# A change to a kernel

A Trainium2 kernel in raw Bass. Each change is traced through the code before it is run; then its result is given, and at the end why.

## The inputs

From the reference program:

~~~python
kernel_name = 'mk_lm_tower_d1_tok_ids256_r4_76e77f'
~~~

The reference program's inputs, by name, type and shape:

~~~text
x: int32 [32, 256]
L0_tok_emb: float32 [64, 128]
L0_tok_pos: float32 [8, 128]
L0_tok_lw1: float32 [128, 256]
L0_tok_lb1: float32 [256]
L0_tok_lw2: float32 [256, 128]
L0_tok_lb2: float32 [128]
L0_tok_lln_g: float32 [128]
L0_tok_lln_b: float32 [128]
L0_tok_pool_w: float32 [128, 128]
L0_tok_pool_b: float32 [128]
L0_tok_msg_w1: float32 [256, 128]
L0_tok_msg_b1: float32 [128]
L0_tok_msg_w2: float32 [128, 128]
L0_tok_msg_b2: float32 [128]
L0_tok_upd_w1: float32 [256, 128]
L0_tok_upd_b1: float32 [128]
L0_tok_upd_w2: float32 [128, 128]
L0_tok_upd_b2: float32 [128]
L0_tok_mln_g: float32 [128]
L0_tok_mln_b: float32 [128]
L0_tok_bc_w: float32 [128, 128]
L0_tok_bc_b: float32 [128]
L0_tok_fln_g: float32 [128]
L0_tok_fln_b: float32 [128]
L0_tok_head_w: float32 [128, 64]
L0_attn_w_qkv: float32 [64, 192]
L0_attn_w_proj: float32 [64, 64]
L0_attn_b_proj: float32 [64]
L0_attn_slopes: float32 [8]
L0_ffn_Wr: float32 [64, 8]
L0_ffn_W1s: float32 [64, 256]
L0_ffn_b1s: float32 [256]
L0_ffn_W2s: float32 [256, 64]
L0_ffn_b2s: float32 [64]
L0_ffn_W1p: float32 [8, 64, 256]
L0_ffn_b1p: float32 [8, 256]
L0_ffn_W2p: float32 [8, 256, 64]
L0_ffn_b2p: float32 [8, 64]
~~~

## The kernel

This version passes the check below. Parts that the changes do not touch are left out, as marked.

~~~python
from contextlib import ExitStack
import concourse.bass as bass
from concourse import mybir
from concourse.alu_op_type import AluOpType as ALU
ACT = mybir.ActivationFunctionType
F32 = mybir.dt.float32
F16 = mybir.dt.float16
BF16 = mybir.dt.bfloat16
I32 = mybir.dt.int32
AX_X = mybir.AxisListType.X
P = 128
VOCAB, POS, DT, ROUNDS, WIN = 64, 8, 128, 3, 4
NB, SEQ = 32, 256
CPB = SEQ // POS
NCHUNK = NB * CPB
HALF = NCHUNK // 2
HB = HALF // CPB
# ... lines 18 to 23 left out
WARM = 8
# ... lines 25 to 27 left out
NQ = NCHUNK // P
QT = P * POS
TAB = DT + D
TABP = TAB + DT
C_ID, C_CEN, C_DIFF, C_CAUS, C_II, C_BLK = 0, 128, 256, 384, 512, 576
C_THR, C_LOW, C_COL, C_INV, C_NEGC, C_END = 640, 648, 712, 720, 752, 880
# ... lines 34 to 38 left out
class Steps:
    def __init__(self, eng, sem):
        self.eng, self.sem, self.origin, self.k = eng, sem, 0, 0
    def step(self, ins):
        ins.then_inc(self.sem, 1)
        self.k += 1
    def settle(self):
        self.eng.wait_ge(self.sem, self.origin + self.k)
# ... lines 47 to 51 left out
        assert self.k == self.per, ("steps in the loop's body", self.k)
        self.origin, self.k = self.start + times * self.per, 0
def build(nc, ids, emb, pos, consts, towerw, towerb, updb2, attnw, bproj, slopes, w1, b1, w2, b2, out):
    mask_rows = nc.dram_tensor("mask_rows", [NQ, E * POS, P], F32).ap()
    out_v = out.rearrange("b (j c) d -> (b j) (c d)", c=POS)
    with ExitStack() as ctx:
        def sb(name, shape, dt=F32):
# ... lines 59 to 64 stand in the diff
        identh = sb("identh", [P, P], F16)
        pair_sum = sb("pair_sum", [P, D], F16)
        tw = sb("tw", [P, T_END])
        tb = sb("tb", [P, B_END])
        updb2_bc = sb("updb2_bc", [P, DT])
        bproj_bc = sb("bproj_bc", [P, D])
        slope_bc = sb("slope_bc", [P, H])
# ... lines 72 to 83 left out
        slab2 = sb("slab2", [P, POS * NCHUNK // 2])
        onehot = slab2[:, :].bitcast(BF16).rearrange("p (c n) -> p c n", c=POS)
        embt = sb("embt", [P, DT])
        postab = sb("postab", [P, 4, DT])
        htab = sb("htab", [P, 4, DT])
        table = sb("table", [P, POS, TABP], BF16)
        table3 = sb("table3", [P, POS, TABP], BF16)
        bcparts = sb("bcparts", [P, 3, NQ, TAB], BF16)
        rt = sb("rt", [P, TAB])
        bx = sb("bx", [P, TAB])
# ... lines 94 to 96 left out
        hT = sb("hT", [P, 2, HALF])
        slab = sb("slab", [P, 10240])
        w1_raw = slab[:, 10240 - NT1 * P:10240]
        pre = slab[:, 0:2 * (WIN + 1) * HALF].rearrange("p (f d n) -> p f d n", f=2, d=WIN + 1)
        slab3 = sb("slab3", [P, 12 * HALF])
        def part3(k, n, dt=F32):
            x = slab3[:, k * HALF:(k + n) * HALF]
            return x if dt is F32 else x.bitcast(dt)
        lnT, g1 = part3(0, 1), part3(1, 2).rearrange("p (f n) -> p f n", f=2)
        xt = part3(3, 1).rearrange("p (t n) -> p t n", t=4)
        locd = part3(4, 2).rearrange("p (c k v) -> p c k v", c=POS, k=2)
        locdb = part3(6, 2).rearrange("p (c k v) -> p c k v", c=POS, k=2)
        tab_top = sb("tab_top", [P, 2, TABP], BF16)
        tab_rest = slab[:, 6 * NCHUNK:6 * NCHUNK + 2 * TABP].rearrange("p (k n) -> p k n", k=2)
        a_sb = part3(8, 2).rearrange("p (f n) -> p f n", f=2)
        msum = part3(10, 2).rearrange("p (f n) -> p f n", f=2)
# ... lines 113 to 119 stand in the diff
        gring = slab[:, 0:GR * QT].rearrange("p (s n) -> p s n", s=GR)
        mb = slab[:, GR * QT:GR * QT + 4 * QT].rearrange("p (s n) -> p s n", s=4)
        h_res = sb("h_res", [P, NQ * POS * D])
        xs1 = sb("xs1", [P, QT], F16)
        xs2 = sb("xs2", [P, NQ * QT], F16)
        u_sb = part3(3, 1).rearrange("p (c n) -> p c n", c=POS)
# ... lines 126 to 129 left out
        q32 = slab[:, 4 * QT:5 * QT].bitcast(F16).rearrange("p (g n) -> p g n", g=2)
        k32 = slab[:, 5 * QT:6 * QT].bitcast(F16).rearrange("p (g n) -> p g n", g=2)
# ... lines 132 to 137 left out
        probs = slab[:, 0:4 * QT].rearrange("p (s j n) -> p s j n", s=2, j=4)
# ... lines 139 to 142 left out
        st = {n: sb(f"st_{n}", [P, POS, 6]) for n in ("t", "u", "f", "a", "c")}
        stx = {n: sb(f"stx_{n}", [P, 6, POS]) for n in ("t", "u", "f", "a", "c")}
        rstd = {n: sb(f"rstd_{n}", [P, POS]) for n in ("t", "u", "f", "a", "c")}
# ... lines 146 to 162 left out
        def s(name):
            if name not in SEMS:
                SEMS[name] = ctx.enter_context(nc.semaphore(name))
            return SEMS[name]
        block = ctx.enter_context(nc.Block())
        @block.sync
        def _(sp):
# ... lines 170 to 175 left out
            for k in range(4):
                if k >= 3:
                    sp.wait_ge(s("onehot_ready"), k - 2)
                sp.dma_start(ids_stage[:, k % 3, :],
                             ids[2 * k * NCHUNK:2 * (k + 1) * NCHUNK].partition_broadcast(P)
# ... lines 181 to 188 left out
            with sp.Fori(0, NQ) as q:
                sp.wait_ge(s("mT_ready"), q + 1)
                sp.dma_start(mask_rows[bass.ds(q, 1)].rearrange("q r p -> (q r) p"), mT[:, :]
                             ).then_inc(s("m_stored"), 16)
            def load_masks(q, free):
                sp.wait_ge(s("m_stored"), q * 16 + 16)
                for pr in range(E // 2):
                    if free is not None:
                        sp.wait_ge(s("m_used"), free + pr)
                    for k in range(2):
                        e = 2 * pr + k
                        sp.dma_start(
                            mb[64 * k:64 * k + 64, pr:pr + 1, :],
                            mask_rows[bass.ds(q, 1), e * POS:(e + 1) * POS, :].rearrange("q r p -> q (r p)")
# ... lines 203 to 209 left out
        def _(pe):
            def mm(o, lhsT, rhs, start=True, stop=True):
                return nc.tensor.matmul(o, lhsT, rhs, start=start, stop=stop, skip_group_check=True)
# ... lines 213 to 232 left out
            mm(PS[:, 4, 128:128 + D], tw[:, T_BCT:T_BCT + P], rt[:, DT:TAB]).then_inc(s("bx_mm"), 1)
            pe.wait_ge(s("locb_ready"), 1)
            pe.wait_ge(s("bx_ready"), 1)
            for c in range(POS + 2):
                bank = 5 + c % 3
                if c < POS:
                    if c >= 3:
                        pe.wait_ge(s("tab_mid"), c - 2)
                    mm(PS[:, bank, 0:TAB], locdb[:, c, :, :], rt[:, :])
                    mm(PS[:, bank, TAB:TABP], locd[:, c, :, :], tw[:, T_PW:T_PW + P]).then_inc(s("tab_mm"), 1)
                if c >= 2:
                    b = c - 2
                    if b % 2 == 0:
                        pe.wait_ge(s("onehot_ready"), b // 2 + 1)
                    pe.wait_ge(s("tab_ready"), b + 1)
                    for f in range(2):
                        oh = onehot[:, b, f * HALF:(f + 1) * HALF]
                        mm(PS[:, 4 * f, :], table[:, b, TAB:TABP], oh, start=b == 0, stop=False)
# ... lines 251 to 256 stand in the diff
                mm(PS[:, 4 * f, :], tw[:, T_MA:T_MA + P], hT[:, f, :]).then_inc(s(f"t_ab{f}"), 1)
            def keep_warm(bank, n):
                for _ in range(n):
                    mm(PS[:, bank, :], identb[:, :], onehot[:, 0, 0:HALF])
            t_first(0, 1)
            pe.wait_ge(s("top_ready"), 1)
            pe.wait_ge(s("ld_rows"), 32)
            for w in range(2 * ROUNDS + 1):
                x, y, rx, ry = w % 2, (w + 1) % 2, w // 2, (w - 1) // 2
                if w >= 1:
                    pe.wait_ge(s(f"t_gu{y}"), ry + 1)
# ... lines 268 to 270 left out
                    i.then_inc(s(f"t_r{y}"), 1)
                if w < 2 * ROUNDS:
                    if w == 1:
                        pe.wait_ge(s("h_ready1"), 1)
                    mm(PS[:, 4 * x + 3, :], tw[:, T_UA:T_UA + P], hT[:, x, :], start=True, stop=False)
                    pe.wait_ge(s(f"t_a{x}"), rx + 1)
                    mm(PS[:, 4 * x, :], top_row[:, :],
# ... lines 278 to 284 stand in the diff
                        i = nc.tensor.transpose(PS[:, 4 * y + 1, t * P:(t + 1) * P], rtok[y][:, t, :], ident)
                    i.then_inc(s(f"t_T{y}"), 1)
                if w + 1 < 2 * ROUNDS:
                    t_first(y, (w + 1) // 2 + 1)
# ... lines 289 to 317 stand in the diff
                for c in range(POS):
                    i = nc.tensor.transpose(psT16[:, c * P:(c + 1) * P], xhl[:, c, :], identh[:, :])
                i.then_inc(s("a_T"), 1)
            def c_transposes(q):
                pe.wait_ge(s("c_lo"), q + 1)
                pe.wait_ge(s("c_hi"), q + 1)
# ... lines 324 to 326 left out
            def c_router(q):
                pe.wait_ge(s("xs2_ready"), q + 1)
                for c in range(POS):
                    x = xs2[:, bass.ds(q * QT + c * P, P)]
# ... lines 331 to 337 left out
            def b_queries_keys(q, uses):
                for u in uses:
# ... lines 340 to 342 left out
                    elif not isinstance(q, int) or q > 0:
# ... lines 344 to 348 left out
            def b_values(q):
                pe.wait_ge(s("a_ucopy"), q * 4 + 8 if not isinstance(q, int) else min(q * 4 + 8, 4 * NQ))
                for n in range(8):
                    o = PS[:, BANK_Q, n * D:(n + 1) * D]
# ... lines 353 to 356 left out
                for b in range(4):
                    o = PS[:, BANK_A, b * D:(b + 1) * D]
# ... lines 359 to 366 left out
            def b_state(q):
                pe.wait_ge(s("ktok_ready"), q + 1)
                pe.wait_ge(s("vdec_ready"), q + 1)
                for b in range(4):
                    i = mm(PS[0:D, BANK_A, 256 + b * D:256 + (b + 1) * D], ktok[:, b, :], vdec[:, b, :])
                i.then_inc(s("kv_mm"), 1)
            def b_scores(q, n):
                b = n // 2
                for j in (2 * (n % 2), 2 * (n % 2) + 1):
                    if not isinstance(q, int) or 16 * q + 4 * b + j - 3 > 0:
# ... lines 377 to 407 left out
            def quad(q, has_n, has_a, has_c):
                pe.wait_ge(s("qk_split"), q * 8 + 8)
                for n in range(8):
# ... lines 411 to 418 left out
                    if n == 1 and has_a:
                        a_rows(q + 2, 0, ("sbd_ready", q + 1))
                        a_rows(q + 2, 1, ("vdec_ready", q + 1))
# ... lines 422 to 429 left out
                    if n in (3, 4) and has_a:
                        a_rows(q + 2, n - 1, None)
# ... lines 432 to 439 left out
                    b_values(q + 1)
                if has_c:
                    pe.wait_ge(s("r_log"), q)
                    c_mask_transpose(q - 1)
                b_project(q)
                if has_n:
# ... lines 446 to 458 stand in the diff
            b_queries_keys(0, range(8))
            b_values(0)
            b_chunk_queries(0)
            quad(0, True, True, False)
            with pe.Fori(1, NQ - 2) as q:
                quad(q, True, True, True)
# ... lines 465 to 467 left out
            def l1(q, t):
                if not isinstance(q, int) or q > 0 or t >= 2:
                    pe.wait_ge(s("gelu_done"), q * NT1 + t - 1)
                for w, first in ((w1_hi, True), (w1_lo, False)):
                    for half in range(2):
                        i = mm(PS[:, 2 * (t % 2) + half, :], w[:, t, :],
                               xs2[:, bass.ds(q * QT + half * 512, 512)], start=first, stop=not first)
                i.then_inc(s("l1_done"), 1)
            def l2(q, u):
# ... lines 477 to 479 left out
                banks = BANK_Q - 2 * (unit % 2)
                if first:
                    need = {0: 0, 1: -1, 2: 1, 3: 2, 4: 3}[unit]
                    if not isinstance(q, int) or 5 * q + need > 0:
                        pe.wait_ge(s("y_used"), q * 5 + need)
                    if unit == 2 and (not isinstance(q, int) or q > 0):
# ... lines 486 to 492 left out
            def fold(q):
                pe.wait_ge(s("ylo_ready"), q + 1)
                for c in range(POS):
                    o = PS[:, BANK_Q, c * D:(c + 1) * D]
# ... lines 497 to 499 left out
            def ffn(q, has_fold, has_next):
                for u in range(NT1 // 2):
# ... lines 502 to 504 left out
                    elif has_next:
# ... lines 506 to 543 left out
        def _(act):
            def a(o, i, f=ACT.Identity, **kw):
                return nc.scalar.activation(o, i, f, **kw)
            act.dma_start(cst[:, :], consts).then_inc(s("ld_cst"), 16)
            act.dma_start(slope_bc[:, :], slopes.partition_broadcast(P)).then_inc(s("ld_slope"), 16)
            act.dma_start(slope_col[:, :], bass.AP(tensor=slopes.tensor, offset=slopes.offset,
# ... lines 550 to 557 left out
            a(kdec[:, :], slope_row[:, :, :], ACT.Exp, scale=cst[:, C_COL + 4:C_COL + 5]).then_inc(s("kdec_ready"), 1)
# ... lines 559 to 566 left out
            a(locd[:, :, :, :], PS[:, 3, :].rearrange("p (c o v) -> p c o v", o=1, v=VOCAB)
              .broadcast_to([P, POS, 2, VOCAB]), bias=tb[:, B_L2:B_L2 + 1]).then_inc(s("loc_ready"), 1)
            act.wait_ge(s("ghc"), 1)
            a(rt[:, DT:TAB], PS[:, 4, 0:D]).then_inc(s("rt_ready"), 1)
# ... lines 571 to 574 left out
            a(bx[:, DT:TAB], PS[:, 4, 128:128 + D]).then_inc(s("bx_ready"), 1)
            for c in range(POS):
                act.wait_ge(s("tab_mm"), c + 1)
                if c >= 2:
                    act.wait_ge(s("tab_mid"), c - 1)
                a(tab_top[:, c % 2, :], PS[:, 5 + c % 3, 0:TABP], ACT.Copy).then_inc(s("tab_hi"), 1)
            for f in range(2):
# ... lines 582 to 590 stand in the diff
                if w >= 1:
                    act.wait_ge(s(f"t_u{y}"), ry + 1)
                    a(gu_sb[:, y, :], PS[:, 4 * y + 3, :], ACT.Gelu, bias=updb1_all[:, :]).then_inc(s(f"t_gu{y}"), 1)
                if w < 2 * ROUNDS:
                    for d in range(WIN + 1):
# ... lines 596 to 616 stand in the diff
                    act.wait_ge(s("a_T"), q)
                a(xhl[:, :, 0:D], xn[:, :, :], ACT.Copy).then_inc(s("a_hi"), 1)
            def a_evacuate(q):
                act.wait_ge(s("a_T"), q + 1)
                if not isinstance(q, int) or q > 0:
                    act.wait_ge(s("qc_mm"), q)
                    act.wait_ge(s("ktok_mm"), q)
                a(xs1[:, :].rearrange("p (n c) -> p c n", c=POS), psT16.rearrange("p (c n) -> p c n", c=POS),
                  ACT.Copy).then_inc(s("xs1_ready"), 1)
            def c_high(q):
                act.wait_ge(s("c_xn"), q + 1)
                if not isinstance(q, int) or q > 0:
                    act.wait_ge(s("c_T"), q)
                a(xhl2[:, :, 0:D], xn2[:, :, :], ACT.Copy).then_inc(s("c_hi"), 1)
            def c_evacuate(q):
                act.wait_ge(s("c_T"), q + 1)
                a(xs2[:, bass.ds(q * QT, QT)], psT16, ACT.Copy).then_inc(s("xs2_ready"), 1)
# ... lines 634 to 636 left out
            def c_mask_copy(q):
                act.wait_ge(s("m_T"), q + 1)
                if not isinstance(q, int) or q > 0:
                    act.wait_ge(s("m_stored"), q * 16)
                a(mT[:, :], PS[0:D, BANK_T, 0:P], ACT.Copy).then_inc(s("mT_ready"), 1)
            def b_high(q, uses):
                for u in uses:
                    act.wait_ge(s("qk_mm"), q * 8 + u + 1)
                    if not isinstance(q, int) or q > 0 or u >= 4:
                        act.wait_ge(s("qk_split"), q * 8 + u - 3)
                    a(qk_hi[:, u % 4, :], PS[:, u % 4, :], ACT.Copy).then_inc(s("qk_hi_ready"), 1)
            def b_value_copies(q):
                act.wait_ge(s("v_mm"), q + 1)
                if not isinstance(q, int) or q > 0:
                    act.wait_ge(s("pv_done"), q * 4)
                pv = PS[:, BANK_Q, :].rearrange("p (n g j d) -> p n g j d", n=8, g=2, j=4)
                for g in range(2):
                    a(vx[:, :, g, :].rearrange("p n (j w) -> p n j w", w=40)[:, :, :, 0:DH], pv[:, :, g, :, :],
                      ACT.Copy).then_inc(s("vx_ready"), 1)
                act.wait_ge(s("ktok_mm"), q + 1)
                a(ktok[:, :, :], PS[:, BANK_A, 0:4 * D].rearrange("p (b n) -> p b n", b=4), ACT.Copy
                  ).then_inc(s("ktok_ready"), 1)
            def b_output_high(q):
                act.wait_ge(s("pv_done"), q * 4 + 4)
                if not isinstance(q, int) or q > 0:
                    act.wait_ge(s("proj_mm"), q)
                for k in range(2):
                    a(ostk[0:D, :].rearrange("p (b a n) -> p b a n", b=4, a=2)[:, :, k, :],
                      PS[64 * k:64 * k + 64, BANK_O, :].rearrange("p (b n) -> p b n", b=4), ACT.Copy
                      ).then_inc(s("ohi_ready"), 1)
            def quad(q, has_n, has_a, has_c):
                for n in range(8):
# ... lines 669 to 674 left out
                    if n == 2 and has_a:
                        a_copies(q + 2, (0,))
                    if n == 3 and has_a:
                        a_copies(q + 2, (1,))
                    if n == 3 and has_c:
                        c_evacuate(q - 1)
                    if n in (4, 5) and has_a:
                        a_copies(q + 2, (n - 2,))
                    if n == 5 and has_c:
                        c_exp(q - 1)
                if has_n:
                    b_high(q + 1, (0, 1, 2, 3))
                b_output_high(q)
                if has_n:
                    b_high(q + 1, (4, 5, 6, 7))
                if has_c:
# ... lines 691 to 697 stand in the diff
            b_high(0, range(8))
            b_value_copies(0)
            quad(0, True, True, False)
            with act.Fori(1, NQ - 2) as q:
                quad(q, True, True, True)
            quad(NQ - 2, True, False, True)
            quad(NQ - 1, False, False, True)
            def y_high(q):
                act.wait_ge(s("y_acc"), q + 1)
                if not isinstance(q, int) or q > 0:
                    act.wait_ge(s("f_mm"), q)
                a(y_hi[:, :], yacc[:, :], ACT.Copy).then_inc(s("yhi_ready"), 1)
            def store(q):
                act.wait_ge(s("f_used"), q + 1)
                act.dma_start(out_v[bass.ds(q * P, P), :], obuf[:, :]).then_inc(s("out_done"), 16)
            def gelu(q, t):
                act.wait_ge(s("l1_done"), q * NT1 + t + 1)
                if not isinstance(q, int) or 9 * q + t // 2 - 2 > 0:
# ... lines 716 to 742 left out
        def _(dve):
            v = nc.vector
            ch = Steps(dve, s("dve_step"))
            tt = v.tensor_tensor
            def stats_tail(n, key, width):
                e, x = st[key], stx[key]
                ch.step(tt(x[:, 0, 0:n], e[:, 0:n, 1], e[:, 0:n, 4], ALU.subtract))
                ch.step(tt(x[:, 1, 0:n], e[:, 0:n, 2], e[:, 0:n, 5], ALU.add))
                ch.step(tt(x[:, 2, 0:n], e[:, 0:n, 1], e[:, 0:n, 4], ALU.add))
                ch.settle()
                ch.step(tt(x[:, 3, 0:n], x[:, 0, 0:n], x[:, 0, 0:n], ALU.mult))
                ch.step(v.tensor_scalar(x[:, 5, 0:n], x[:, 2, 0:n], 0.5, None, ALU.mult))
                ch.settle()
                ch.step(v.scalar_tensor_tensor(x[:, 0, 0:n], x[:, 3, 0:n], width / 4.0, x[:, 1, 0:n],
                                               ALU.mult, ALU.add))
                ch.settle()
                v.tensor_scalar(x[:, 4, 0:n], x[:, 0, 0:n], 1.0 / width, EPS, ALU.mult, ALU.add
                                ).then_inc(s("stats_" + key), 1)
            dve.wait_ge(s("ld_cst"), 16)
            v.tensor_copy(identb[:, :], ident).then_inc(s("identb_ready"), 1)
            v.tensor_copy(identh[:, :], ident).then_inc(s("identb_ready"), 1)
            dve.wait_ge(s("ld_slope"), 32)
            v.tensor_copy(slope_row[:, :, :], slope_bc[:, :].rearrange("p (h o) -> p h o", o=1)
                          .broadcast_to([P, H, DH])).then_inc(s("slope_ready"), 1)
            v.tensor_scalar(neg_slope[:, :], slope_bc[:, :], -1.0, None, ALU.mult).then_inc(s("slope_ready"), 1)
            v.tensor_copy(rt[:, 0:DT], ident).then_inc(s("rt_id"), 1)
            v.tensor_copy(pair_sum[:, :], cst[:, C_II:C_II + D]).then_inc(s("zero_ready"), 1)
            dve.wait_ge(s("ld_emb"), 64)
            for k in range(4):
                tt(htab[:, k, :], embt[:, :], postab[:, k, :], ALU.add).then_inc(s("htab_ready"), 1)
            dve.wait_ge(s("htab_ready"), 4)
            for k in range(4):
                ch.step(v.bn_stats(st["t"][:, k, :], htab[:, k, :]))
            ch.settle()
            stats_tail(4, "t", DT)
            dve.wait_ge(s("rstd_t"), 1)
            for k in range(4):
                v.tensor_scalar(xt[:, k, :], htab[:, k, :], stx["t"][:, 5, k:k + 1], rstd["t"][:, k:k + 1],
                                ALU.subtract, ALU.mult).then_inc(s("xt_ready"), 1)
            dve.wait_ge(s("ld_tow"), 32)
            ch.step(v.tensor_copy(fb_bc[:, :], tb[:, B_FB:B_FB + 1].broadcast_to([P, P])))
            ch.step(v.tensor_copy(bx[:, 0:DT], tw[:, T_BC:T_BC + DT]))
            ch.settle()
            v.tensor_scalar(gh[:, :], tw[:, T_HW:T_HW + D], tb[:, B_FG:B_FG + 1], None, ALU.mult
                            ).then_inc(s("gh_ready"), 1)
            for k in range(4):
# ... lines 789 to 793 left out
                v.tensor_scalar(onehot[:, 2 * k:2 * k + 2, :], ids_stage[:, k % 3, :],
                                cst[:, C_COL:C_COL + 1], None, ALU.is_equal).then_inc(s("onehot_ready"), 1)
            for c in range(POS):
                dve.wait_ge(s("tab_hi"), c + 1)
                top, acc = tab_top[:, c % 2, :], PS[:, 5 + c % 3, 0:TABP]
                ch.step(v.scalar_tensor_tensor(table[:, c, :], top, cst[:, C_COL + 3:C_COL + 4], acc,
                                               ALU.mult, ALU.add))
                if c >= 2:
                    dve.wait_ge(s("tab_ready"), c - 1)
                tt(tab_rest[:, c % 2, :], acc, top, ALU.subtract).then_inc(s("tab_mid"), 1)
            dve.wait_ge(s("decay_raw"), 8)
            tt(decay[:, :, :, :].rearrange("p j g c -> p (j g) c"), decay[:, :, :, :].rearrange("p j g c -> p (j g) c"),
               cst[:, C_CAUS:C_CAUS + CH].rearrange("p (o c) -> p o c", o=1).broadcast_to([P, H, CH]), ALU.mult
               ).then_inc(s("decay_ready"), 1)
            dve.wait_ge(s("dec_raw"), 1)
            v.tensor_scalar(dec[:, :], dec[:, :], DH ** -0.5 / SW ** 2, None, ALU.mult).then_inc(s("decay_ready"), 1)
            inv = cst[:, C_INV:C_INV + CPB].rearrange("p (o n) -> p o n", o=1).broadcast_to([P, HB, CPB])
            def seqs(x):
                return x.rearrange("p (b n) -> p b n", b=HB)
            for f in range(2):
                for d in range(1, WIN + 1):
                    ch.step(v.memset(seqs(pre[:, f, d, :])[:, :, 0:d], 0.0))
            def messages(f, r, lags):
                for d in lags:
                    if d == 0:
                        dve.wait_ge(s(f"t_a{f}"), r + 1)
                    tt(seqs(pre[:, f, d, :])[:, :, d:CPB], seqs(PS[:, 4 * f + 1, :])[:, :, 0:CPB - d],
                       seqs(a_sb[:, f, :])[:, :, d:CPB], ALU.add).then_inc(s(f"t_pre{f}"), 1)
            def message_sum(f, r):
                dve.wait_ge(s(f"t_g{f}"), 5 * r + 2)
                ch.step(tt(msum[:, f, :], pre[:, f, 0, :], pre[:, f, 1, :], ALU.add))
                for d in range(2, WIN + 1):
                    dve.wait_ge(s(f"t_g{f}"), 5 * r + d + 1)
                    ch.settle()
                    i = tt(msum[:, f, :], msum[:, f, :], pre[:, f, d, :], ALU.add)
# ... lines 829 to 876 stand in the diff
                    i.then_inc(s("a_stat"), 1)
                if pairs[-1] == 3:
                    dve.wait_ge(s("a_stat"), q * 4 + 4)
# ... lines 880 to 885 stand in the diff
                    ch.step(v.bn_stats(st["a"][:, c, :], h_res[:, bass.ds(q * POS * D + c * D, D)]))
                ch.settle()
                stats_tail(8, "a", D)
            def c_stats(q):
                if not isinstance(q, int) or q >= 0:
                    dve.wait_ge(s("h2_done"), q + 1)
                for c in (1, 2, 3, 4, 5, 6, 7, 0):
                    ch.step(v.bn_stats(st["c"][:, c, :], h_res[:, bass.ds(q * POS * D + c * D, D)]))
                ch.settle()
                stats_tail(8, "c", D)
            def c_logits(q):
                dve.wait_ge(s("r_mm"), q + 1)
                ps = PS[:, BANK_T, 0:POS * E].rearrange("p (c e) -> p c e", c=POS)
                ch.step(v.tensor_reduce(rmax[:, 0, :], ps, op=ALU.max, axis=AX_X))
                ch.settle()
                tt(rlog[:, :, :], ps, bc_d(rmax[:, 0, :], E), ALU.subtract).then_inc(s("r_log"), 1)
            def c_top2(q):
                dve.wait_ge(s("r_exp"), q + 1)
                ch.step(v.tensor_reduce(rmax[:, 1, :], rexp[:, :, :], op=ALU.add, axis=AX_X))
                ch.settle()
                ch.step(v.reciprocal(rmax[:, 2, :], rmax[:, 1, :]))
                ch.settle()
                ch.step(tt(rw[:, :, :], rexp[:, :, :], bc_d(rmax[:, 2, :], E), ALU.mult))
                ch.settle()
                wj = rw[:, :, :].rearrange("p c (o j) -> p c o j", o=1).broadcast_to([P, POS, E, E])
                we = rw[:, :, :].rearrange("p c (e o) -> p c e o", o=1).broadcast_to([P, POS, E, E])
                tt(rge[:, :, :, :], wj, we, ALU.is_ge).then_inc(s("r_ge"), 1)
            def c_top2_rest(q):
                dve.wait_ge(s("r_df"), q + 1)
                ch.step(v.tensor_reduce(rank[:, :, :], rdf[:, :, :, :], op=ALU.add, axis=AX_X))
                ch.settle()
                thr = cst[:, C_THR:C_THR + E].rearrange("p (o n) -> p o n", o=1).broadcast_to([P, POS, E])
                ch.step(tt(rank[:, :, :], rank[:, :, :], thr, ALU.is_lt))
                ch.settle()
                ch.step(tt(rw[:, :, :], rw[:, :, :], rank[:, :, :], ALU.mult))
                ch.settle()
                ch.step(v.tensor_reduce(rmax[:, 1, :], rw[:, :, :], op=ALU.add, axis=AX_X))
                ch.settle()
                ch.step(v.reciprocal(rmax[:, 3, :], rmax[:, 1, :]))
                ch.settle()
                if not isinstance(q, int) or q > 0:
                    dve.wait_ge(s("m_T"), q)
                tt(mtok[:, 0:POS * E].rearrange("p (e c) -> p c e", e=E), rw[:, :, :], bc_d(rmax[:, 3, :], E),
                   ALU.mult).then_inc(s("m_ready"), 1)
            def b_split(q, uses):
                for u in uses:
                    dst, g, half = (q32, k32)[u // 4], u // 2 % 2, u % 2
                    dve.wait_ge(s("qk_hi_ready"), q * 8 + u + 1)
                    if u == 0 and (not isinstance(q, int) or q > 0):
                        dve.wait_ge(s("scores"), q * 16)
                    v.scalar_tensor_tensor(
                        dst[:, g, half * 512:(half + 1) * 512], qk_hi[:, u % 4, :],
                        cst[:, C_COL + 1 + u // 4:C_COL + 2 + u // 4], PS[:, u % 4, :], ALU.mult, ALU.add
                    ).then_inc(s("qk_split"), 1)
            def b_decayed_values(q):
                dve.wait_ge(s("vx_ready"), q * 2 + 2)
                if not isinstance(q, int) or q > 0:
                    dve.wait_ge(s("kv_mm"), q)
                pv = PS[:, BANK_Q, :].rearrange("p (b a n) -> p b a n", b=4, a=2)[:, :, 0, :]
                tt(vdec[:, :, :], pv, kdec[:, :].rearrange("p (o n) -> p o n", o=1).broadcast_to([P, 4, D]),
                   ALU.mult).then_inc(s("vdec_ready"), 1)
            def b_decayed_queries(q):
                dve.wait_ge(s("qc_mm"), q + 1)
                if not isinstance(q, int) or q > 0:
                    dve.wait_ge(s("pv_done"), q * 4)
                tt(qdec[0:D, :, :], PS[0:D, BANK_T, :].rearrange("p (b n) -> p b n", b=4),
                   dec[:, :].rearrange("p (o n) -> p o n", o=1).broadcast_to([D, 4, CH]), ALU.mult
                   ).then_inc(s("qdec_ready"), 1)
            def b_masked_state(q):
                dve.wait_ge(s("kv_mm"), q + 1)
                tt(sbd[0:D, :, :], PS[0:D, BANK_A, 256:512].rearrange("p (b n) -> p b n", b=4),
                   cst[0:D, C_BLK:C_BLK + D].rearrange("p (o n) -> p o n", o=1).broadcast_to([D, 4, D]), ALU.mult
                   ).then_inc(s("sbd_ready"), 1)
            def b_mask(q, n):
                b = n // 2
                for j in (2 * (n % 2), 2 * (n % 2) + 1):
                    dve.wait_ge(s("scores"), q * 16 + 4 * b + j + 1)
                    if j == 0 and (not isinstance(q, int) or 4 * q + b - 1 > 0):
                        dve.wait_ge(s("pv_done"), q * 4 + b - 1)
                    tt(probs[:, b % 2, j, :].rearrange("p (a n) -> p a n", a=2),
                       PS[:, j, :].rearrange("p (a n) -> p a n", a=2),
                       decay[:, j, :, :].rearrange("p (o g) c -> p o (g c)", o=1).broadcast_to([P, 2, 2 * CH]),
                       ALU.mult).then_inc(s("mask_done"), 1)
            def b_output_low(q):
                for k in range(2):
# ... lines 971 to 973 left out
                    tt(lo, PS[64 * k:64 * k + 64, BANK_O, :].rearrange("p (b n) -> p b n", b=4), hi, ALU.subtract
                       ).then_inc(s("olo_ready"), 1)
            def b_residual(q):
                hq = h_res[:, bass.ds(q * POS * D, POS * D)]
                dve.wait_ge(s("proj_mm"), q + 1)
                dve.wait_ge(s("h_bias"), q + 1)
                v.scalar_tensor_tensor(hq, PS[:, BANK_O, :], SW ** -2, hq, ALU.mult, ALU.add
                                       ).then_inc(s("h2_done"), 1)
            def quad(q, has_n, has_a, has_c):
                for n in range(8):
# ... lines 984 to 988 left out
                    if n in (2, 3, 4, 5) and has_a:
                        a_stats(q + 2, (n - 2,))
# ... lines 991 to 998 left out
                if has_c:
                    c_top2_rest(q - 1)
                b_output_low(q)
                if has_n:
                    b_split(q + 1, (4, 5, 6, 7))
                    b_decayed_values(q + 1)
# ... lines 1005 to 1011 stand in the diff
            dve.wait_ge(s("decay_ready"), 2)
            b_split(0, range(8))
            b_decayed_values(0)
            b_decayed_queries(0)
            a_hidden_stats(1)
            quad(0, True, True, False)
# ... lines 1018 to 1027 left out
            def use_unit(q, unit):
                acc = PS[:, BANK_Q - 2 * (unit % 2):BANK_Q + 2 - 2 * (unit % 2), :]
                dve.wait_ge(s("l2_done"), q * 9 + 2 * unit + 1)
                y2 = yacc[:, :].rearrange("p (k n) -> p k n", k=2)
                if unit == 0:
                    if not isinstance(q, int) or q > 0:
# ... lines 1034 to 1038 left out
                v.scalar_tensor_tensor(ytmp[:, :].rearrange("p (k n) -> p k n", k=2), acc, b2_sb[:, unit:unit + 1],
                                       mb[:, pr, :].rearrange("p (k n) -> p k n", k=2), ALU.add, ALU.mult
                                       ).then_inc(s("y_used"), 1)
                dve.wait_ge(s("y_used"), q * 5 + unit + 1)
                tt(yacc[:, :], yacc[:, :], ytmp[:, :], ALU.add).then_inc(s("m_used"), 1)
                dve.wait_ge(s("m_used"), q * 4 + unit)
            def y_low(q):
                dve.wait_ge(s("yhi_ready"), q + 1)
                if not isinstance(q, int) or q > 0:
                    dve.wait_ge(s("f_mm"), q)
                tt(y_lo[:, :], yacc[:, :], y_hi[:, :], ALU.subtract).then_inc(s("ylo_ready"), 1)
            def finish(q):
                dve.wait_ge(s("f_mm"), q + 1)
                if not isinstance(q, int) or q > 0:
                    dve.wait_ge(s("out_done"), q * 16)
                tt(obuf[:, :], PS[:, BANK_Q, :], h_res[:, bass.ds(q * POS * D, POS * D)], ALU.add).then_inc(s("f_used"), 1)
# ... lines 1055 to 1070 left out
        def _(pool):
# ... lines 1072 to 1075 left out
            g.memset(table3[:, :, :], 0.0).then_inc(s("table3_zero"), 1)
            pool.wait_ge(s("table3_zero"), 1)
            def power(key, count, n=POS):
                pool.wait_ge(s("stats_" + key), count)
                g.tensor_tensor(rstd[key][:, 0:n], stx[key][:, 4, 0:n], minus_half[:, 0:n], ALU.pow
                                ).then_inc(s("rstd_" + key), 1)
            power("t", 1, 4)
            def split(raw, hi, lo, ready):
                chp.step(g.tensor_scalar(raw, raw, SW, 0.0, ALU.mult, ALU.add))
                chp.settle()
                chp.step(g.tensor_copy(hi, raw))
                chp.settle()
                g.tensor_tensor(lo, raw, hi, ALU.subtract).then_inc(s(ready), 1)
# ... lines 1089 to 1091 left out
            chp.step(g.memset(top_row[:, :], 0.0))
            chp.settle()
# ... lines 1094 to 1097 left out
            for c in range(POS):
                pool.wait_ge(s("tab_mid"), c + 1)
                g.tensor_tensor(table3[64:128, c, :], tab_rest[64:128, c % 2, :], table[64:128, c, :], ALU.subtract
# ... lines 1101 to 1107 left out
            for r in range(ROUNDS):
                power("t", r + 2, 4)
                power("u", r + 1, 4)
            def bc_d(x, width):
                return x.rearrange("p (c o) -> p c o", o=1).broadcast_to([P, POS, width])
            def bc_row(x):
                return x.rearrange("p (o n) -> p o n", o=1).broadcast_to([P, POS, D])
            def h_rows(q):
                return h_res[:, bass.ds(q * POS * D, POS * D)].rearrange("p (c n) -> p c n", c=POS)
            def a_hidden(q):
                power("f", q + 1)
                pool.wait_ge(s("rstd_f"), q + 1)
                pool.wait_ge(s("a_ucopy"), q * 4 + 4)
                g.tensor_tensor(xn[:, :, :], u_sb[:, :, :], bc_d(rstd["f"][:, :], D), ALU.mult
                                ).then_inc(s("a_u_used"), 1)
                pool.wait_ge(s("a_u_used"), q + 1)
                g.tensor_tensor(h_rows(q), xn[:, :, :], bc_row(hb[:, :]), ALU.add).then_inc(s("a_h"), 1)
            def normalize(q, key, x, x_hl):
                power(key, q + 1)
                chp.step(g.tensor_tensor(x[:, :, :], h_rows(q), bc_d(stx[key][:, 5, :], D), ALU.subtract))
                chp.settle()
                pool.wait_ge(s("rstd_" + key), q + 1)
                g.tensor_tensor(x[:, :, :], x[:, :, :], bc_d(rstd[key][:, :], D), ALU.mult
                                ).then_inc(s(key + "_xn"), 1)
                if key == "a":
                    g.tensor_tensor(h_rows(q), h_rows(q), bc_row(bproj_bc[:, :]), ALU.add).then_inc(s("h_bias"), 1)
                pool.wait_ge(s(key + "_xn"), q + 1)
                pool.wait_ge(s(key + "_hi"), q + 1)
                g.tensor_tensor(x_hl[:, :, D:2 * D], x[:, :, :], x_hl[:, :, 0:D], ALU.subtract
                                ).then_inc(s(key + "_lo"), 1)
            def c_ranks(q):
                low = cst[:, C_LOW:C_LOW + E * E].rearrange("p (o n) -> p o n", o=1).broadcast_to([P, POS, E * E])
                flat = rge[:, :, :, :].rearrange("p c e j -> p c (e j)")
                pool.wait_ge(s("r_ge"), q + 1)
                chp.step(g.tensor_tensor(flat, flat, low, ALU.mult))
                chp.settle()
                g.tensor_tensor(rdf[:, :, :, :], rge[:, :, :, :], rge[:, :, :, :].rearrange("p c e j -> p c j e"),
                                ALU.subtract).then_inc(s("r_df"), 1)
# ... lines 1146 to 1169 left out
def shape_constants():
# ... lines 1171 to 1173 left out
    c[:, C_CEN:C_CEN + P] = np.eye(P) - 1.0 / DT
# ... lines 1175 to 1192 left out
def laid_out(inputs):
# ... lines 1194 to 1217 left out
    arrays = {
        "ids": a["x"].reshape(NCHUNK, POS).T.reshape(-1),
# ... lines 1220 to 1246 left out
~~~

## The check

Each version is built for the chip and then run in the instruction-level simulator with its race detector on. The run must end, and the outputs must be finite and agree with the reference within bounds. A version can fail by a data race, a semaphore race, a deadlock, NaN or inf, wrong values, a read of memory that it has not written, or a refusal by the build. The simulator fills memory that was never written with NaN and refuses most reads of bytes that still belong to an earlier tile.

## Change 1, to the kernel above

~~~diff
--- before.py
+++ after.py
@@ -59,6 +59,8 @@
             return ctx.enter_context(nc.sbuf_tensor(name, shape, dt))
         PS = ctx.enter_context(nc.psum_tensor("PS", [P, 8, 512], F32))
         BANK_A, BANK_T, BANK_Q, BANK_O = 4, 5, 6, 7
+        def rows_bank(q, pair):
+            return (2, 3)[pair % 2] if isinstance(q, int) and q == 0 else (BANK_A, BANK_Q)[pair % 2]
         cst = sb("cst", [P, C_END])
         ident = cst[:, C_ID:C_ID + P]
         identb = sb("identb", [P, P], BF16)
@@ -113,7 +115,7 @@
         agg_sb = a_sb
         gu_sb = msum
         rtok = lnT.rearrange("p (t n) -> p t n", t=4), g1[:, 0, :].rearrange("p (t n) -> p t n", t=4)
-        bc_rest = slab[:, 0:NQ * TAB // 2]
+        bc_rest = slab[:, 6 * NCHUNK:6 * NCHUNK + NQ * TAB // 2]
         ids_stage = slab[:, 0:6 * NCHUNK].bitcast(I32).rearrange("p (k n) -> p k n", k=3)
         psT16 = PS[:, BANK_T, :].bitcast(F16)
         GR = 6
@@ -251,6 +253,28 @@
                         i = mm(PS[:, 4 * f, :], table3[:, b, TAB:TABP], oh, start=False, stop=b == POS - 1)
                         if b == POS - 1:
                             i.then_inc(s("summ"), 1)
+            def a_rows(q, pair, free):
+                bank = rows_bank(q, pair)
+                if pair >= 2:
+                    pe.wait_ge(s("a_ucopy"), q * 4 + pair - 1)
+                elif free is not None:
+                    pe.wait_ge(s(free[0]), free[1])
+                for c in (2 * pair, 2 * pair + 1):
+                    o = PS[:, bank, (c % 2) * TAB:(c % 2 + 1) * TAB]
+                    oh = onehot[:, c:c + 1, bass.ds(q * P, P)]
+                    for part in range(3):
+                        mm(o, identb[:, :], bcparts[:, part:part + 1, bass.ds(q, 1), :], start=part == 0, stop=False)
+                    mm(o, oh, table[:, c, 0:TAB], start=False, stop=False)
+                    i = mm(o, oh, table3[:, c, 0:TAB], start=False, stop=True)
+                i.then_inc(s("a_mm"), 1)
+            def chunk_adds(f):
+                pe.wait_ge(s(f"h_ready{f}"), ROUNDS + 1)
+                if f == 1:
+                    pe.wait_ge(s("bc_ready"), 1)
+                for k in range(4):
+                    o = PS[:, k // 2, (k % 2) * TAB:(k % 2 + 1) * TAB]
+                    i = mm(o, hT[:, f, k * P:(k + 1) * P], bx[:, :])
+                i.then_inc(s("bc_mm"), 1)
             def t_first(f, k):
                 pe.wait_ge(s(f"h_ready{f}"), k)
                 mm(PS[:, 4 * f + 1, :], tw[:, T_MB:T_MB + P], hT[:, f, :])
@@ -278,7 +302,12 @@
                        updb2_bc[:, :].rearrange("p (o n) -> p o n", o=1).broadcast_to([P, 4, DT]), start=True, stop=False)
                     for t in range(4):
                         mm(PS[:, 4 * x, t * P:(t + 1) * P], hT[:, x, t * P:(t + 1) * P], ident, start=False, stop=False)
-                if w >= 1:
+                if w == 2 * ROUNDS:
+                    pe.wait_ge(s("identb_ready"), 2)
+                    pe.wait_ge(s("bc_ready"), 1)
+                    a_rows(0, 0, None)
+                    a_rows(0, 1, None)
+                elif w >= 1:
                     keep_warm(4 * y + 3, WARM)
                     pe.wait_ge(s(f"t_xc{y}"), 4 * ry + 4)
                     for t in range(4):
@@ -289,29 +318,11 @@
                 if w < 2 * ROUNDS:
                     pe.wait_ge(s(f"t_sum{x}"), rx + 1)
                     mm(PS[:, 4 * x + 2, :], tw[:, T_M2:T_M2 + P], msum[:, x, :]).then_inc(s(f"t_agg{x}"), 1)
+                    if w == 2 * ROUNDS - 1:
+                        chunk_adds(0)
                     pe.wait_ge(s(f"t_aggs{x}"), rx + 1)
                     mm(PS[:, 4 * x + 3, :], tw[:, T_UB:T_UB + P], agg_sb[:, x, :], start=False, stop=True
                        ).then_inc(s(f"t_u{x}"), 1)
-            for f in range(2):
-                pe.wait_ge(s(f"h_ready{f}"), ROUNDS + 1)
-                for q in range(4 * f, 4 * f + 4):
-                    o = PS[:, q // 2, (q % 2) * TAB:(q % 2 + 1) * TAB]
-                    i = mm(o, hT[:, q // 4, (q % 4) * P:(q % 4 + 1) * P], bx[:, :])
-                i.then_inc(s("bc_mm"), 1)
-            def a_rows(q, pair, free):
-                bank = BANK_A if pair % 2 == 0 else BANK_Q
-                if pair >= 2:
-                    pe.wait_ge(s("a_ucopy"), q * 4 + pair - 1)
-                elif free is not None:
-                    pe.wait_ge(s(free[0]), free[1])
-                for c in (2 * pair, 2 * pair + 1):
-                    o = PS[:, bank, (c % 2) * TAB:(c % 2 + 1) * TAB]
-                    oh = onehot[:, c:c + 1, bass.ds(q * P, P)]
-                    for part in range(3):
-                        mm(o, identb[:, :], bcparts[:, part:part + 1, bass.ds(q, 1), :], start=part == 0, stop=False)
-                    mm(o, oh, table[:, c, 0:TAB], start=False, stop=False)
-                    i = mm(o, oh, table3[:, c, 0:TAB], start=False, stop=True)
-                i.then_inc(s("a_mm"), 1)
             def a_transposes(q):
                 pe.wait_ge(s("a_lo"), q + 1)
                 pe.wait_ge(s("a_hi"), q + 1)
@@ -446,13 +457,13 @@
                     if has_c:
                         pe.wait_ge(s("mT_ready"), q)
                     b_chunk_queries(q + 1)
-            pe.wait_ge(s("identb_ready"), 2)
-            pe.wait_ge(s("bc_ready"), 1)
+            a_rows(0, 2, None)
+            a_rows(0, 3, None)
+            chunk_adds(1)
             for pair in range(4):
-                a_rows(0, pair, None)
-            for pair in range(4):
-                a_rows(1, pair, ("a_ucopy", 3 + pair))
+                a_rows(1, pair, None)
             a_transposes(0)
+            pe.wait_ge(s("bc_ready"), 2)
             pe.wait_ge(s("wa_ready"), 1)
             pe.wait_ge(s("zero_ready"), 5)
             pe.wait_ge(s("xs1_ready"), 1)
@@ -582,9 +593,22 @@
                 act.wait_ge(s("summ"), f + 1)
                 a(hT[:, f, :], PS[:, 4 * f, :], bias=tb[:, B_PB:B_PB + 1], scale=1.0 / POS
                   ).then_inc(s(f"h_ready{f}"), 1)
+            def a_copies(q, pairs):
+                for c2 in pairs:
+                    act.wait_ge(s("a_stat"), q * 4 + c2 + 1)
+                    if c2 == 0 and (not isinstance(q, int) or q > 0):
+                        act.wait_ge(s("a_u_used"), q)
+                    src = PS[:, rows_bank(q, c2), 0:2 * TAB].rearrange("p (c n) -> p c n", c=2)[:, :, DT:TAB]
+                    a(u_sb[:, 2 * c2:2 * c2 + 2, :], src, ACT.Copy).then_inc(s("a_ucopy"), 1)
+            def chunk_high(f):
+                act.wait_ge(s("bc_mm"), f + 1)
+                a(bcparts[:, 0, 4 * f:4 * f + 4, :].rearrange("p (k a) n -> p k (a n)", k=2),
+                  PS[:, 0:2, 0:2 * TAB], ACT.Copy).then_inc(s("bc_hi"), 1)
             act.wait_ge(s("updb1_ready"), 1)
             for w in range(2 * ROUNDS + 1):
                 x, y, rx, ry = w % 2, (w + 1) % 2, w // 2, (w - 1) // 2
+                if w == 2 * ROUNDS:
+                    chunk_high(0)
                 if w < 2 * ROUNDS:
                     act.wait_ge(s(f"t_ab{x}"), rx + 1)
                     a(a_sb[:, x, :], PS[:, 4 * x, :], bias=tb[:, B_M1:B_M1 + 1]).then_inc(s(f"t_a{x}"), 1)
@@ -596,21 +620,12 @@
                         act.wait_ge(s(f"t_pre{x}"), 5 * rx + d + 1)
                         v = pre[:, x, d, :].rearrange("p (b n) -> p b n", b=HB)[:, :, d:CPB]
                         a(v, v, ACT.Gelu).then_inc(s(f"t_g{x}"), 1)
+                if w == 2 * ROUNDS:
+                    a_copies(0, (0, 1))
                 if w >= 1:
                     act.wait_ge(s(f"t_T{y}"), ry + 1)
                     a(hT[:, y, :], PS[:, 4 * y + 1, :], bias=tb[:, B_MB:B_MB + 1], scale=tb[:, B_MG:B_MG + 1]
                       ).then_inc(s(f"h_ready{y}"), 1)
-            for f in range(2):
-                act.wait_ge(s("bc_mm"), f + 1)
-                a(bcparts[:, 0, 4 * f:4 * f + 4, :].rearrange("p (k a) n -> p k (a n)", k=2),
-                  PS[:, 2 * f:2 * f + 2, 0:2 * TAB], ACT.Copy).then_inc(s("bc_hi"), 1)
-            def a_copies(q, pairs):
-                for c2 in pairs:
-                    act.wait_ge(s("a_stat"), q * 4 + c2 + 1)
-                    if c2 == 0 and (not isinstance(q, int) or q > 0):
-                        act.wait_ge(s("a_u_used"), q)
-                    src = PS[:, BANK_A if c2 % 2 == 0 else BANK_Q, 0:2 * TAB].rearrange("p (c n) -> p c n", c=2)[:, :, DT:TAB]
-                    a(u_sb[:, 2 * c2:2 * c2 + 2, :], src, ACT.Copy).then_inc(s("a_ucopy"), 1)
             def a_high(q):
                 act.wait_ge(s("a_xn"), q + 1)
                 if not isinstance(q, int) or q > 0:
@@ -691,7 +706,8 @@
                     c_mask_copy(q - 1)
                 if has_n:
                     b_value_copies(q + 1)
-            a_copies(0, (0, 1, 2, 3))
+            a_copies(0, (2, 3))
+            chunk_high(1)
             a_copies(1, (0, 1, 2, 3))
             a_high(0)
             a_evacuate(0)
@@ -829,48 +845,11 @@
                     if d < WIN:
                         ch.step(i)
                 i.then_inc(s(f"t_sum{f}"), 1)
-            for w in range(2 * ROUNDS + 1):
-                x, y, rx, ry = w % 2, (w + 1) % 2, w // 2, (w - 1) // 2
-                key = "tu"[y]
-                if w >= 1:
-                    dve.wait_ge(s(f"t_agg{y}"), ry + 1)
-                    tt(seqs(agg_sb[:, y, :]), seqs(PS[:, 4 * y + 2, :]), inv, ALU.mult).then_inc(s(f"t_aggs{y}"), 1)
-                if w < 2 * ROUNDS:
-                    messages(x, rx, (0, 1))
-                if w >= 1:
-                    dve.wait_ge(s(f"t_r{y}"), ry + 1)
-                    for t in range(4):
-                        ch.step(v.bn_stats(st[key][:, t, :], PS[:, 4 * y, t * P:(t + 1) * P]))
-                    ch.settle()
-                    stats_tail(4, key, DT)
-                if w < 2 * ROUNDS:
-                    messages(x, rx, (2, 3, 4))
-                if w >= 1:
-                    dve.wait_ge(s("rstd_" + key), ry + 1 + (y == 0))
-                    for t in range(4):
-                        v.tensor_scalar(rtok[y][:, t, :], PS[:, 4 * y, t * P:(t + 1) * P], stx[key][:, 5, t:t + 1],
-                                        rstd[key][:, t:t + 1], ALU.subtract, ALU.mult).then_inc(s(f"t_xc{y}"), 1)
-                if w < 2 * ROUNDS:
-                    message_sum(x, rx)
-            rest = bc_rest.rearrange("p (k n) -> p k n", k=2)
-            def bc_split(f):
-                dve.wait_ge(s("bc_hi"), f + 1)
-                parts = [bcparts[:, k, 4 * f:4 * f + 4, :].rearrange("p (k a) n -> p k (a n)", k=2) for k in range(3)]
-                ch.step(tt(rest, PS[:, 2 * f:2 * f + 2, 0:2 * TAB], parts[0], ALU.subtract))
-                ch.settle()
-                ch.step(v.tensor_copy(parts[1], rest))
-                ch.settle()
-                tt(parts[2], rest, parts[1], ALU.subtract).then_inc(s("bc_ready"), 1)
-                dve.wait_ge(s("bc_ready"), f + 1)
-            bc_split(0)
-            dve.wait_ge(s("kdec_ready"), 1)
-            def bc_d(x, width):
-                return x.rearrange("p (c o) -> p c o", o=1).broadcast_to([P, POS, width])
             def a_stats(q, pairs):
                 for c2 in pairs:
                     dve.wait_ge(s("a_mm"), q * 4 + c2 + 1)
                     for c in (2 * c2, 2 * c2 + 1):
-                        bank = BANK_A if c2 % 2 == 0 else BANK_Q
+                        bank = rows_bank(q, c2)
                         i = v.bn_stats(st["f"][:, c, :], PS[:, bank, (c % 2) * TAB:(c % 2) * TAB + DT])
                         if c % 2 == 0:
                             ch.step(i)
@@ -880,6 +859,46 @@
                     if not isinstance(q, int) or q > 0:
                         dve.wait_ge(s("rstd_f"), q)
                     stats_tail(8, "f", DT)
+            rest = bc_rest.rearrange("p (k n) -> p k n", k=2)
+            def bc_split(f):
+                dve.wait_ge(s("bc_hi"), f + 1)
+                parts = [bcparts[:, k, 4 * f:4 * f + 4, :].rearrange("p (k a) n -> p k (a n)", k=2) for k in range(3)]
+                ch.step(tt(rest, PS[:, 0:2, 0:2 * TAB], parts[0], ALU.subtract))
+                ch.settle()
+                ch.step(v.tensor_copy(parts[1], rest))
+                ch.settle()
+                tt(parts[2], rest, parts[1], ALU.subtract).then_inc(s("bc_ready"), 1)
+                dve.wait_ge(s("bc_ready"), f + 1)
+            for w in range(2 * ROUNDS + 1):
+                x, y, rx, ry = w % 2, (w + 1) % 2, w // 2, (w - 1) // 2
+                key = "tu"[y]
+                if w >= 1:
+                    dve.wait_ge(s(f"t_agg{y}"), ry + 1)
+                    tt(seqs(agg_sb[:, y, :]), seqs(PS[:, 4 * y + 2, :]), inv, ALU.mult).then_inc(s(f"t_aggs{y}"), 1)
+                if w < 2 * ROUNDS:
+                    messages(x, rx, (0, 1))
+                else:
+                    bc_split(0)
+                if w >= 1:
+                    dve.wait_ge(s(f"t_r{y}"), ry + 1)
+                    for t in range(4):
+                        ch.step(v.bn_stats(st[key][:, t, :], PS[:, 4 * y, t * P:(t + 1) * P]))
+                    ch.settle()
+                    stats_tail(4, key, DT)
+                if w < 2 * ROUNDS:
+                    messages(x, rx, (2, 3, 4))
+                else:
+                    a_stats(0, (0, 1))
+                if w >= 1:
+                    dve.wait_ge(s("rstd_" + key), ry + 1 + (y == 0))
+                    for t in range(4):
+                        v.tensor_scalar(rtok[y][:, t, :], PS[:, 4 * y, t * P:(t + 1) * P], stx[key][:, 5, t:t + 1],
+                                        rstd[key][:, t:t + 1], ALU.subtract, ALU.mult).then_inc(s(f"t_xc{y}"), 1)
+                if w < 2 * ROUNDS:
+                    message_sum(x, rx)
+            dve.wait_ge(s("kdec_ready"), 1)
+            def bc_d(x, width):
+                return x.rearrange("p (c o) -> p c o", o=1).broadcast_to([P, POS, width])
             def a_hidden_stats(q):
                 dve.wait_ge(s("a_h"), q + 1)
                 for c in (1, 2, 3, 4, 5, 6, 7, 0):
@@ -1005,7 +1024,7 @@
                 b_residual(q)
                 if has_n:
                     b_decayed_queries(q + 1)
-            a_stats(0, (0, 1, 2, 3))
+            a_stats(0, (2, 3))
             bc_split(1)
             a_hidden_stats(0)
             a_stats(1, (0, 1, 2, 3))
~~~

### Trace

1. The hunks, in the diff's order.
 - `rows_bank`: quad 0 uses banks 2 and 3; other quads use BANK_A (4) and BANK_Q (7 or 6; the constant reads 6).
 - `bc_rest` moves to slab column 6*NCHUNK.
 - PE: `a_rows` is moved up, and `chunk_adds(f)` is new (banks 0 and 1, waits `h_ready{f}` and, for f = 1, `bc_ready`, increments `bc_mm`).
 - PE tower loop: `if w >= 1` becomes `if w == 2 * ROUNDS: ... elif w >= 1:`.
 - PE: `chunk_adds(0)` is added at w = 5, and the old `bc_mm` loop is removed.
 - PE prologue after the tower: `a_rows(0, 2)`, `a_rows(0, 3)`, `chunk_adds(1)`, `a_rows(1, ...)`, then `bc_ready` >= 2.
 - ACT: `a_copies` moves up, `chunk_high(f)` is new, and w = 6 gets `chunk_high(0)` and `a_copies(0, (0, 1))`.
 - ACT prologue: `a_copies(0, (2, 3))` and `chunk_high(1)`.
 - DVE: `a_stats` and `bc_split` move up. w = 6 gets `bc_split(0)` and `a_stats(0, (0, 1))`. The prologue becomes `a_stats(0, (2, 3))`.

2. Sizes. NCHUNK = 1024, HALF = 512, NQ = 8 and ROUNDS = 3. `BANK_Q` holds 8*D columns in one bank, so D = 64 and TAB = 192. Two rows take 384 fp32, below the bank's 512.

3. `bc_rest` now covers slab columns 6144 to 6912. `pre` takes 0 to 5120, so the old address would have overlapped buffers still live at w = 6, and the new one does not. `tab_rest` takes 6144 to 6784. Its Pool readers feed `table3`, which the tower's first `summ` matmuls consume, long before `bc_split(0)`. That reuse is ordered by the chain from `summ` to `h_ready`.

4. Can `chunk_adds(0)` at w = 5 start, and are banks 0 and 1 free? At w = 5, x = 1, y = 0, ry = 2. `h_ready0` gets 1 from the initial copy and one each at w = 1, 3 and 5, giving 4 = ROUNDS + 1. The w = 5 transposes are issued by PE before `chunk_adds(0)`, and they waited for `t_xc0` >= 12, so DVE has finished with bank 0. ACT reads bank 1 into `hT[:, 0]` before it increments `h_ready0`. PE can proceed, and both banks are drained.

5. Does ACT's `chunk_high(0)` at the head of w = 6 block anything? It needs `bc_mm` >= 1, which PE gives at w = 5 without needing ACT's w = 6 work. DVE at w = 6 first waits for `t_agg1` >= 3, issued before `chunk_adds(0)`, then gives `t_aggs1`. PE then gives `t_u1` = 3. `bc_split(0)` waits for `bc_hi` = 1 and gives `bc_ready` = 1. This part flows.

6. PE at w = 6: x = 0, y = 1, rx = 3, ry = 2. It waits for `t_gu1` >= 3, which ACT gives after `t_u1`. The omitted lines finish the round's residual product and `i.then_inc(s(f"t_r{y}"), 1)` follows. The branch then reads `if w == 2 * ROUNDS:`, with waits on `identb_ready` and `bc_ready` followed by `a_rows(0, 0, None)` and `a_rows(0, 1, None)`. Pair 0 writes bank 2 and pair 1 bank 3. Bank 2's last reader is DVE's `agg_sb[:, 0]` at w = 5. Bank 3's is ACT's Gelu of `gu_sb[:, 0]` at w = 5. Both precede `t_gu0` and `bc_ready`, so the banks are free.

7. What else does that branch govern? `keep_warm(4 * y + 3, WARM)`, `pe.wait_ge(s(f"t_xc{y}"), 4 * ry + 4)`, `for t in range(4):`, the transpose `PS[:, 4 * y + 1, t * P:(t + 1) * P]` from `rtok[y]`, and `i.then_inc(s(f"t_T{y}"), 1)` are all in the body of `elif w >= 1`. The hunk covers old lines 278 to 284 and the transpose line follows directly, with the increment at the same depth as `keep_warm`. No line is hidden between them. So are the transposes issued at w = 6? The first condition is true at w = 6, so the `elif` body is skipped.

8. Count `t_T1`. It increments when y = 1, that is w even and at least 2.
 - w = 2: value 1.
 - w = 4: value 2.
 - w = 6: previously 3, now no increment.

 `t_T0` increments at w = 1, 3 and 5 and reaches 3, so only half 1 loses its final round.

9. Who waits for the third? ACT at w = 6 runs `if w >= 1: act.wait_ge(s(f"t_T{y}"), ry + 1)`, which is `t_T1` >= 3. Before it, `a_copies(0, (0, 1))` waits for `a_stat` 1 and 2. DVE supplies these in `a_stats(0, (0, 1))` after `bc_split(0)` and the residual statistics, with `a_mm` 1 and 2 from PE. ACT passes those and then stops at `t_T1` >= 3 with the semaphore at 2.

10. Could a later PE instruction supply it? After the loop PE issues `a_rows(0, 2)` (needs `a_ucopy` >= 1), `a_rows(0, 3)` (needs >= 2), and `chunk_adds(1)`. Both copies were made, so the rows run. `chunk_adds(1)` waits for `h_ready1` >= 4. `h_ready1` has 1 from the start and one each at w = 2 and w = 4, so it stands at 3, and the fourth belongs to the ACT copy blocked in step 9. No printed transpose after this point increments `t_T1`: `a_transposes` increments `a_T`.

11. The other engines follow. DVE writes `rtok[1]` and raises `t_xc1` to 12, which nobody now consumes. It goes on to `a_stats(0, (2, 3))`, then `bc_split(1)` waits for `bc_hi` >= 2, needing `chunk_high(1)` behind the blocked ACT wait. Pool's `a_hidden` needs `a_ucopy` >= 4, also behind ACT. Nothing breaks the stall.

12. Does a race appear first? `a_rows(0, 2)` rewrites bank 2 after `a_ucopy` 1. That copy itself followed `a_stat` 1, so both readers of pair 0 are done. Bank 3 is the same with `a_ucopy` 2. Bank 4, still read by DVE for `t_xc1`, is untouched because quad 0 uses banks 2 and 3. Banks 0 and 1 are read by ACT then DVE, ordered by `bc_hi`. `u_sb` (part3 columns 1536 to 2048) shares bytes with neither `rtok` (0 to 1024) nor `g1`; `xt` was last used for the tables. No unordered access turns up before the stall.

13. Weighing. The missing last-round transposes leave `t_T1` at 2 against a wait for 3 on every schedule, and `h_ready1` at 3 against 4. The operands in the new lines are of forms already legal for PE, ACT and DVE, so the build has no visible reason to refuse. The forecast is a hang: ACT and PE stop at the end of the tower, with DVE and Pool behind them.

Verdict before the run: it deadlocks (chance of passing: 3 in 100).

### Result

The version deadlocked.

~~~text
DeadlockException: Deadlock detected!
simulate(): machine quiescent with 16 timeline(s) still parked — deadlock:
  The program has branches, so an instruction said to be still to come may never run.
  Core 0: ACT is stuck at I-2621 (Activ
~~~

## Trying a fix

Steps 7 to 9 found it: ACT, parked in the message, waits for `t_T1` >= 3 because `elif w >= 1` also skips the last transposes. Only `keep_warm` should yield to the new rows; the `t_xc1` wait, transposes and increment need their own `if w >= 1`.

~~~diff
--- before.py
+++ after.py
@@ -310,4 +310,5 @@
                 elif w >= 1:
                     keep_warm(4 * y + 3, WARM)
+                if w >= 1:
                     pe.wait_ge(s(f"t_xc{y}"), 4 * ry + 4)
                     for t in range(4):
~~~

At w = 6 PE now issues the two row pairs, waits for `t_xc1` >= 12, transposes and raises `t_T1` to 3, so ACT can raise `h_ready1` to 4. DVE reaches `t_xc1` after `a_stats(0, (0, 1))`, whose rows PE issued first, so no cycle appears. The transposes use bank 5, apart from rows in 2 and 3. The remaining risk is a left-out user of slab columns 6144 to 6912, which could show as a race. Chance of passing: 90 in 100.

The patched version passed the check.

The printed part of the message names ACT but not the semaphore, so `t_T1` comes from the trace. The passing run bears it out: restoring the last `t_xc1` wait, the transposes and their `t_T1` increment was enough for the simulator's check. The patched version was not run on a chip. The patch cures the fault: the last transposes are really issued. It gives up nothing of the change, whose row pairs still replace `keep_warm` at w = 6. The forecast's risk about slab columns 6144 to 6912 rested on left-out lines, and no race showed there. No printed line needs the same mend.

## Why change 1 failed

The deciding rule is the code's semaphore count: a wait for at least a value passes only if enough increments are issued. Before the change, a plain `if w >= 1:` gave each ACT wait for `t_T0` or `t_T1` its PE increment, on the last trip too. A chip would hang as well: the Trainium skill's page on debugging hangs lists unsatisfiable semaphore waits as a cause. Not run there.

The trace in hindsight. The verdict was right, by the true cause. Steps 7 to 9 decided it, and steps 10 and 11 recount correctly.

One side remark in step 3 does not hold on the printed lines: "the old address would have overlapped buffers still live at w = 6". The old range was columns 0 to 768, which in `pre` is half 0, lags 0 and 1; their last printed use is `message_sum(0, 2)` at w = 4. Half 1 begins at 2560. Any other use live at w = 6 would be in left-out lines.

The deadlock settles that the stall comes. Step 12's finding of no unordered access is borne out in the simulator by the patched version.

To carry over. When a new first branch turns an `if` into an `elif`, list every increment in its body and recount each semaphore, on every trip that takes the new branch, against the waits that need it.
